# A change to a kernel

A Trainium2 kernel in raw Bass. Each change is traced through the code before it is run; then its result is given, and at the end why.

## The inputs

The reference program's inputs, by name, type and shape:

~~~text
x: float32 [32, 64, 256]
ctx_512: float32 [32, 1601, 64]
L0_xattn_Wq: float32 [256, 256]
L0_xattn_Wkv_expand: float32 [512, 64]
L0_xattn_Wout: float32 [256, 256]
L0_attn_Wq: float32 [256, 2048]
L0_attn_Wk: float32 [256, 512]
L0_attn_Wv: float32 [256, 512]
L0_attn_Wo: float32 [2048, 256]
L0_ffn_norm_w: float32 [256]
L0_ffn_w_gv: float32 [2048, 256]
L0_ffn_w_out: float32 [256, 1024]
~~~

## The kernel

This version passes the check below. Parts that the changes do not touch are left out, as marked.

~~~python
from contextlib import ExitStack
import numpy as np
import concourse.bass as bass
from concourse import mybir
F32 = mybir.dt.float32
F32R = mybir.dt.float32r
BF16 = mybir.dt.bfloat16
ALU = mybir.AluOpType
ACT = mybir.ActivationFunctionType
AX = mybir.AxisListType
ADD_ALL = bass.bass_isa.ReduceOp.add
P = 128
BATCH, SQ, D = 32, 64, 256
L = 64
ROWS = BATCH * SQ
TILES = ROWS // P
CT = 4
CHUNKS = TILES // CT
CR = CT * P
CB = CR // SQ
KD = D // P
XH, XD = 16, 16
OCT = 8
XV = XD + 1
# ... lines 25 to 27 left out
FH = 4 * D
FK = FH // P
# ... lines 30 to 34 left out
PIECE = 512
U = 4
AHEAD = 3
FACTORS = 3
def build(nc, x, ctxT, x_wqT, x_wkT, x_wvT, x_woutT, a_wq, a_wk, a_wv, a_wo, f_norm, f_wgvT, f_woutT,
          c_ident, c_causal, c_cosq, c_cosk, out):
    es = ExitStack()
    with es:
        def sb(name, shape, dt=F32):
            return es.enter_context(nc.sbuf_tensor(name, shape, dt))
        def sem(name):
            return es.enter_context(nc.semaphore(name))
        xres = sb("xres", [P, TILES, D])
# ... lines 48 to 53 stand in the diff
        round_bias = sb("round_bias", [P, 1])
        unround_bias = sb("unround_bias", [P, 1])
        bn = sb("bn", [P, CT, 6])
        mv_c = sb("mv_c", [P, CT, 2])
        carrier = sb("carrier", [P, 4 + CHUNKS])
        mv = sb("mv", [P, TILES, 2])
        veps = sb("veps", [P, 4, TILES])
# ... lines 61 to 71 left out
        wgv = sb("wgv", [P, KD, 2 * FH], BF16)
        wdown = sb("wdown", [P, FK, D], BF16)
        sc_sb = sb("sc_sb", [P, 2, 1024])
        pT_sb = sb("pT_sb", [P, 2, 1024])
        qT_sb = sb("qT_sb", [P, 1024])
        small = sb("small", [P, 8, 16])
        wabs = sb("wabs", [P, 2, CHUNKS])
        wtot = sb("wtot", [P, 2, CHUNKS])
# ... lines 80 to 82 left out
        with ExitStack() as p1:
            def sb1(name, shape, dt=F32):
                return p1.enter_context(nc.sbuf_tensor(name, shape, dt))
            xwq_hi = sb1("xwq_hi", [P, KD, D], F32R)
            xwq_lo = sb1("xwq_lo", [P, KD, D], F32R)
            xwk = sb1("xwk", [P, D])
            xwv = sb1("xwv", [P, D])
# ... lines 90 to 96 stand in the diff
            xoT = sb1("xoT", [P, KD, P])
        with ExitStack() as p2:
            def sb2(name, shape, dt=F32):
                return p2.enter_context(nc.sbuf_tensor(name, shape, dt))
# ... lines 101 to 107 left out
        with ExitStack() as p3:
            def sb3(name, shape, dt=F32):
                return p3.enter_context(nc.sbuf_tensor(name, shape, dt))
# ... lines 111 to 114 left out
        psum = es.enter_context(nc.psum_tensor("psum", [P, 8, 512], F32))
# ... lines 116 to 123 left out
        s_fpiece = sem("mlp_slice_loaded")
        s_zero = sem("constants_set")
        s_set_dve = sem("vector_set_up")
        s_split = sem("attention_weights_split")
        s_psplit = sem("pool_split_steps")
        s_abs = sem("mlp_weights_summed")
        s_tot = sem("mlp_weight_totals")
# ... lines 131 to 136 left out
        s_rstd = sem("rstd_ready")
        p1_hn = sem("p1_rows_normalised")
        p1_hT = sem("p1_rows_transposed")
        p1_hi = sem("p1_hT_hi_ready")
        p1_lo = sem("p1_hT_lo_ready")
        p1_q = sem("p1_q_projected")
        p1_k = sem("p1_k_projected")
        p1_v = sem("p1_v_projected")
        p1_qe = sem("p1_q_in_sbuf")
        p1_ke = sem("p1_k_in_sbuf")
        p1_kbd = sem("p1_block_diagonal_k_ready")
        p1_ve = sem("p1_v_in_sbuf")
        p1_s = sem("p1_scores_ready")
        p1_sm = sem("p1_scores_masked")
        p1_mx = sem("p1_max_ready")
        p1_sh = sem("p1_scores_shifted")
        p1_p = sem("p1_probs_ready")
        p1_pT = sem("p1_probs_transposed")
        p1_pe = sem("p1_probsT_in_sbuf")
        p1_o = sem("p1_pv_ready")
        p1_rc = sem("p1_sum_inverted")
        p1_on = sem("p1_o_normalised")
        p1_oT = sem("p1_o_transposed")
        p1_oe = sem("p1_oT_in_sbuf")
        p1_y = sem("p1_y_projected")
        p1_x = sem("p1_residual_updated")
# ... lines 163 to 208 left out
        qT1 = qT_sb[:, :].rearrange("p (m r) -> p m r", m=KD)
# ... lines 210 to 212 left out
        s2_sb = sc_sb[:, 0, CR:2 * CR]
        yT_sb = sc_sb[:, 1, :].rearrange("p (c r) -> p c r", c=KD)
        pT2 = pT_sb[:, :, :].rearrange("p g (t n) -> p g t n", t=CT)
        u_sb = hn
        ur_sb = stage[:, 0, :].rearrange("p (i d) -> p i d", i=2)
        ln_sb = stage[:, 1, :].rearrange("p (i d) -> p i d", i=2)
        def bank(i, n=1):
# ... lines 220 to 227 stand in the diff
            return [(c, i // 2 - 1, 2 * (i % 2) + k) for k in range(2)]
        def projected(c, i, first):
            if i < 4 and first:
                return [], []
            b, g = (c - 1, AG - 2 + i // 2) if i < 4 else (c, i // 2 - 2)
            h = GH * g + 2 * (i % 2)
            return ([(b, h), (b, h + 1)], []) if i == 3 else ([(b, h)], [(b, h + 1)])
# ... lines 235 to 242 stand in the diff
        fo_flat = f_woutT.rearrange("(p k) n -> p (k n)", p=P)
        wq_d, wk_d, wv_d, wo_d, gv_d, fo_d = (k_on_p(w) for w in (a_wq, a_wk, a_wv, a_wo, f_wgvT, f_woutT))
        def cols(dram, sbuf_list, k, n0):
            return dram[:, k, n0:n0 + PIECE], [t[:, k, n0:n0 + PIECE] for t in sbuf_list]
        att_pieces = [cols(wq_d, (wq_hi, wq_lo), k, n) for k in range(KD) for n in range(0, AH * AD, PIECE)]
        att_pieces += [cols(d, (wkv_hi[:, i], wkv_lo[:, i]), k, 0)
                       for i, d in enumerate((wk_d, wv_d)) for k in range(KD)]
# ... lines 250 to 255 left out
        N_ATT, N_MLP = len(att_pieces), len(mlp_pieces)
        def transpose(dst, src, idn):
            return nc.tensor.matmul(dst, src, idn, start=True, stop=True, is_transpose=True)
        block = es.enter_context(nc.Block())
        @block.sync
        def _(sp):
            for c in range(CHUNKS):
                sp.dma_start(xres[:, c * CT:(c + 1) * CT, :],
                             x_d[:, c * CT:(c + 1) * CT, :]).then_inc(s_x[c], 16)
            def load_piece(i):
                if i >= 2:
                    sp.wait_ge(s_pieceused, i - 1)
                dst, src = stage[:, i % 2, :], (att_pieces + mlp_pieces)[i][0]
# ... lines 269 to 285 stand in the diff
            sp.wait_ge(p1_x, TILES)
            sp.dma_start(norm_w[:, :], f_norm.to_broadcast([P, D])).then_inc(s_norm, 16)
            with sp.Fori(0, CHUNKS) as it:
                sp.wait_ge(p3_y, it * CT + CT)
                sp.dma_start(out_d[:, bass.ds(it * CT, CT), :],
                             xres[:, bass.ds(it * CT, CT), :]).then_inc(s_out, 16)
            sp.wait_ge(s_out, 16 * CHUNKS)
        @block.gpsimd
        def _(pool):
            pool.wait_ge(s_zero, 4)
            def inv_root(use, c, ready, n_uses=1):
                pool.wait_ge(s_mv, ready)
                sl = slice(c * CT, (c + 1) * CT)
                nc.gpsimd.tensor_tensor(rstd[:, use:use + n_uses, sl], veps[:, use:use + n_uses, sl],
                                        power[:, 0:n_uses * CT].rearrange("p (u t) -> p u t", u=n_uses),
                                        ALU.pow).then_inc(s_rstd, 1)
            def split(i):
                hi, lo = att_pieces[i][1]
                pool.wait_ge(s_piece[i % 2], 16 * (i // 2 + 1))
                nc.gpsimd.tensor_scalar(hi, stage[:, i % 2, :], 1.0, None, ALU.mult).then_inc(s_psplit, 1)
                pool.wait_ge(s_psplit, i + 1)
# ... lines 307 to 322 stand in the diff
                pool.wait_ge(s_piece[b], 16 * (n // 2 + 1))
                st = stage[:, b, :]
                nc.gpsimd.tensor_scalar(st, st, winv[:, which:which + 1], 1.0,
                                        ALU.mult, ALU.min).then_inc(s_pq, 1)
                pool.wait_ge(s_pq, 2 * i + 1)
                nc.gpsimd.tensor_scalar(st, st, -1.0, ROUND, ALU.max, ALU.add).then_inc(s_pq, 1)
                pool.wait_ge(s_pq, 2 * i + 2)
                nc.gpsimd.tensor_scalar(dst, st, -ROUND, None, ALU.add).then_inc(s_pieceused, 1)
# ... lines 331 to 333 left out
            for t in range(TILES):
# ... lines 335 to 338 left out
                nc.gpsimd.tensor_tensor(u_sb[:, t % U, :], u_sb[:, t % U, :], norm_w[:, :],
                                        ALU.mult).then_inc(p3_u, 1)
                nc.gpsimd.tensor_scalar(ln_sb[:, i, :], xres[:, t, :], mv[:, t, 0:1], rstd[:, 2, t:t + 1],
                                        ALU.subtract, ALU.mult).then_inc(p3_r, 1)
                pool.wait_ge(p3_r, 2 * t + 1)
                nc.gpsimd.tensor_tensor(xres[:, t, :], xres[:, t, :], ln_sb[:, i, :],
                                        ALU.add).then_inc(p3_r, 1)
        @block.scalar
        def _(act):
# ... lines 348 to 351 left out
            act.wait_ge(s_zero, 3)
            act.dma_start(xwk[0:L, :], x_wkT).then_inc(s_w1, 16)
            act.dma_start(xwv[0:L, :], x_wvT).then_inc(s_w1, 16)
            act.dma_start(xwout[:, :, :], k_on_p(x_woutT)).then_inc(s_w1, 16)
# ... lines 356 to 419 stand in the diff
            def v_front(c, j):
                act.wait_ge(p2_v, c * CT + j + 1)
                for e in range(2):
                    rows = slice(e * SQ, (e + 1) * SQ)
                    last = nc.scalar.copy(vpad[rows, e, j, :], psum[rows, j % 2, :])
                last.then_inc(p2_ve, 1)
# ... lines 426 to 430 left out
            def evacuate_yT(c):
                act.wait_ge(p2_y, c + 1)
                nc.scalar.copy(yT_sb[:, :, :], bank(6, 2)).then_inc(p2_ye, 1)
            def phase_2(c, first, more):
                for i in range(PAIRS):
                    act.wait_ge(p2_sT, c * PAIRS + i + 1)
                    nc.scalar.copy(sT_sb, bank(2)).then_inc(p2_se, 1)
# ... lines 438 to 444 left out
                    nc.scalar.copy(pT2[:, i // 2 % 2, :, (i % 2) * P:(i % 2 + 1) * P],
                                   bank(2).rearrange("p (t n) -> p t n", t=CT)).then_inc(p2_pe, 1)
# ... lines 447 to 451 left out
            act.wait_ge(p1_x, TILES)
# ... lines 453 to 521 left out
        def _(dve):
            nc.vector.memset(xwk[:, :], 0.0).then_inc(s_zero, 1)
            nc.vector.memset(xwv[:, :], 0.0).then_inc(s_zero, 1)
            nc.vector.memset(ctx_c[:, :], 0.0).then_inc(s_zero, 1)
            nc.vector.memset(power[:, :], -0.5).then_inc(s_zero, 1)
            nc.vector.memset(round_bias[:, :], ROUND)
            nc.vector.memset(unround_bias[:, :], -ROUND)
            nc.vector.memset(vbd[:, :, :, :, :], 0.0).then_inc(s_zero, 1)
            dve.wait_ge(s_zero, 5)
            nc.vector.memset(vbd[0:SQ, :, :, 0, XD:XV], 1.0)
# ... lines 532 to 538 stand in the diff
            nc.vector.tensor_tensor(xwq_lo[:, :, :], xwq_raw, f32(xwq_hi[:, :, :]),
                                    ALU.subtract).then_inc(s_set_dve, 1)
            def chunk_stats(use, first, n):
                for j in range(CT):
                    nc.vector.bn_stats(bn[:, j, :], xres[:, first + j, :]).then_inc(s_stat, 1)
                dve.wait_ge(s_stat, n * 2 * CT + CT)
                nc.vector.memset(carrier[:, 0:1], 0.0)
                for j in range(CT):
                    nc.vector.bn_aggr(mv_c[:, j, :], bn[:, j, :]).then_inc(s_stat, 1)
                dve.wait_ge(s_stat, (n + 1) * 2 * CT)
                last = nc.vector.tensor_scalar(veps[:, use, bass.ds(first, CT)], mv_c[:, :, 1],
                                               1.0, EPS, ALU.mult, ALU.add)
                if use == 2:
                    nc.vector.tensor_scalar(veps[:, 3, bass.ds(first, CT)], mv_c[:, :, 1],
                                            1.0 + EPS, EPS * EPS, ALU.mult, ALU.add)
                nc.vector.tensor_scalar(mv[:, bass.ds(first, CT), :], mv_c[:, :, :],
                                        1.0, None, ALU.mult).then_inc(s_mv, 1)
            def normalise(use, it, done):
                for j in range(CT):
                    nc.vector.tensor_scalar(hn[:, j, :], xres[:, it * CT + j, :],
                                            mv[:, it * CT + j, 0:1], rstd[:, use, bass.ds(it * CT + j, 1)],
                                            ALU.subtract, ALU.mult).then_inc(done, 1)
            def per_head(ap, n):
                return ap.unsqueeze(2).to_broadcast([P, ap.shape[1], n])
            def low_half(hi_ready, lo_ready, banks, c):
                dve.wait_ge(hi_ready, c + 1)
                nc.vector.tensor_tensor(hT_lo[:, :, :].rearrange("p k r -> p (k r)"), bank(banks, 2),
                                        f32(hT_hi[:, :, :]).rearrange("p k r -> p (k r)"),
                                        ALU.subtract).then_inc(lo_ready, 1)
            def v_front(c):
                dve.wait_ge(p1_v, c + 1)
                for e in range(2):
# ... lines 571 to 641 stand in the diff
            nc.vector.tensor_reduce(wmean[:, :], wtot[:, :, :], AX.X, ALU.add).then_inc(s_set_dve, 1)
            dve.wait_ge(s_set_dve, 5)
            for i, n in enumerate((2 * FH * D, FH * D)):
                last = nc.vector.tensor_scalar(wscale[:, i:i + 1], wmean[:, i:i + 1], 1.0 / n, 1e-5,
                                               ALU.mult, ALU.max)
            last.then_inc(s_set_dve, 1)
            dve.wait_ge(s_set_dve, 6)
            nc.vector.reciprocal(winv[:, :], wscale[:, :]).then_inc(s_scale, 1)
            def per_batch(cos):
                return cos[:, :].unsqueeze(1).to_broadcast([P, CB, SQ])
            def k_front(c, g):
                dve.wait_ge(p2_k, c * AG + g + 1)
                nc.vector.tensor_tensor(kT[:, g, :].rearrange("p (b k) -> p b k", b=CB),
                                        bank(g % 2).rearrange("p (b k) -> p b k", b=CB),
                                        per_batch(cosk), ALU.mult).then_inc(p2_ke, 1)
            def evacuate_q(c, h):
                dve.wait_ge(p2_q, c * AH + h + 1)
                nc.vector.tensor_tensor(qT2[:, h % 2, :, :],
                                        bank(h % 2).rearrange("p (b k) -> p b k", b=CB),
                                        per_batch(cosq), ALU.mult).then_inc(p2_qe, 1)
            def o_low(c, g, t):
                dve.wait_ge(p2_oh, (c * AG + g) * CT + t + 1)
                def rows(ap):
                    return ap[:, g % 2, :, t * P:(t + 1) * P].rearrange("p h (b q) -> p h b q", b=2)
                nc.vector.tensor_tensor(rows(oT_lo),
                                        bank(4 + t % 2).rearrange("p (b h q) -> p h b q", b=2, h=GH),
                                        f32(rows(oT_hi)), ALU.subtract).then_inc(p2_ol, 1)
            def update_residual(c, y_banks=6):
                dve.wait_ge(p2_yt, c + 1)
                for j in range(CT):
                    n = c * CT + j
                    nc.vector.tensor_tensor(xres[:, n, :], xres[:, n, :],
                                            psum[:, y_banks + j // 2, (j % 2) * D:(j % 2 + 1) * D],
                                            ALU.add).then_inc(p2_x, 1)
                dve.wait_ge(p2_x, c * CT + CT)
                nc.vector.memset(carrier[:, 2:3], 0.0)
                chunk_stats(2, c * CT, c + 2 * CHUNKS)
            def phase_2(c, first, more):
                s = s2_sb.rearrange("p (b k) -> p b k", b=CB)
                ps = bank(3).rearrange("p (b k) -> p b k", b=CB)
# ... lines 682 to 719 left out
            def phase_3(c, part):
# ... lines 721 to 755 left out
                for j in part:
                    n, f = c * CT + j, rowf[:, j % U, :]
                    rows, hid_rows = has(c, j + AHEAD), has(c, j)
# ... lines 759 to 782 left out
                    nc.vector.tensor_scalar(f[:, STEP + a:STEP + b], f[:, STEP + a:STEP + b], 1e-5, 1.0 / QB,
                                            ALU.max, ALU.mult).then_inc(p3_f, 1)
                    dve.wait_ge(p3_f, FACTORS * (n + AHEAD) + 1)
                    nc.vector.reciprocal(f[:, INV + a:INV + b], f[:, STEP + a:STEP + b]).then_inc(p3_f, 1)
                    nc.vector.tensor_tensor(f[:, WORTH + a:WORTH + b], f[:, STEP + a:STEP + b],
                                            wscale[:, a:b], ALU.mult).then_inc(p3_f, 1)
            dve.wait_ge(s_rstd, 2 * CHUNKS)
# ... lines 790 to 809 left out
        def _(pe):
# ... lines 811 to 814 left out
            def transpose_rows(c, banks, normalised, done):
                for j in range(CT):
                    pe.wait_ge(normalised, c * CT + j + 1)
                    for k in range(KD):
                        last = transpose(psum[:, banks + k, j * P:(j + 1) * P], hn[:, j, k * P:(k + 1) * P],
                                         ident[:, :])
                last.then_inc(done, 1)
            pe.wait_ge(s_const, 16 * 4)
# ... lines 823 to 841 stand in the diff
            def q_front(c):
                pe.wait_ge(p1_lo, c + 1)
                for m in range(KD):
                    ms = slice(m * P, (m + 1) * P)
                    for k in range(KD):
# ... lines 847 to 938 stand in the diff
                else:
                    pe.wait_ge(p2_lo, c + 1)
                gs = slice(g * AD, (g + 1) * AD)
                for k in range(KD):
                    last = three_passes(bank(g % 2), wkv_hi[:, 0, k, gs], wkv_lo[:, 0, k, gs],
                                        hT_hi[:, k, :], hT_lo[:, k, :], k)
                last.then_inc(p2_k, 1)
            def v_front(c, j):
                pe.wait_ge(p2_qe, c * AH + j + 3)
                rs = slice(j * P, (j + 1) * P)
                for k in range(KD):
                    last = three_passes(bank(j % 2), hT_hi[:, k, rs], hT_lo[:, k, rs],
                                        wkv_hi[:, 1, k, :], wkv_lo[:, 1, k, :], k)
                last.then_inc(p2_v, 1)
# ... lines 953 to 964 left out
            def attend(c, g, t):
                pe.wait_ge(p2_pe, c * PAIRS + 2 * g + 2)
                if g == 0 and t == 0:
                    pe.wait_ge(p2_ve, c * CT + CT)
                if t >= 2 or g >= 1:
                    pe.wait_ge(p2_ol, (c * AG + g) * CT + t - 1)
                for e in range(2):
                    last = nc.tensor.matmul(psum[:, 4 + t % 2, e * 2 * P:(e + 1) * 2 * P],
                                            vpad[:, e, t, g * AD:(g + 1) * AD], pT2[:, g % 2, t, :],
                                            start=True, stop=True, skip_group_check=True)
                last.then_inc(p2_o, 1)
# ... lines 976 to 991 left out
            def phase_2(c, first, more):
                for i in range(PAIRS):
# ... lines 994 to 998 left out
                    for b in range(CB):
                        last = nc.tensor.matmul(
                            psum[(b % 2) * SQ:(b % 2 + 1) * SQ, 2, (b // 2) * P:(b // 2 + 1) * P],
                            kT[:, i // 2, b * SQ:(b + 1) * SQ], qT2[:, :, b, :], start=True, stop=True,
                            skip_group_check=True)
# ... lines 1004 to 1072 left out
            def phase_3(c):
# ... lines 1074 to 1095 left out
                def transpose_hidden(o):
# ... lines 1097 to 1100 left out
                    else:
                        pe.wait_ge(p2_x, TILES)
# ... lines 1103 to 1115 left out
                for j in steps(c):
# ... lines 1117 to 1123 left out
                    if has(c, j - 1):
                        transpose_hidden(j - 1)
            phase_3(0)
            with pe.Fori(1, CHUNKS - 1) as it:
                phase_3(it)
            phase_3(CHUNKS - 1)
# ... lines 1130 to 1136 stand in the diff
    return {"c_ident": np.eye(P, dtype=f32), "c_causal": causal, "c_cosq": cos,
            "c_cosk": (cos * f32(2.0 * AD ** -0.5)).astype(f32)}
def kernel(x, ctx_512, L0_xattn_Wq, L0_xattn_Wkv_expand, L0_xattn_Wout, L0_attn_Wq, L0_attn_Wk, L0_attn_Wv,
           L0_attn_Wo, L0_ffn_norm_w, L0_ffn_w_gv, L0_ffn_w_out):
# ... lines 1141 to 1166 left out
~~~

## The check

Each version is built for the chip and then run in the instruction-level simulator with its race detector on. The run must end, and the outputs must be finite and agree with the reference within bounds. A version can fail by a data race, a semaphore race, a deadlock, NaN or inf, wrong values, a read of memory that it has not written, or a refusal by the build. The simulator fills memory that was never written with NaN and refuses most reads of bytes that still belong to an earlier tile.

## Change 1, to the kernel above

~~~diff
--- before.py
+++ after.py
@@ -48,6 +48,7 @@
         ident = sb("ident", [P, P])
         ident_bf = sb("ident_bf", [P, P], BF16)
         causal = sb("causal", [P, SQ])
+        causal_bf = sb("causal_bf", [P, OCT * SQ], BF16)
         cosq = sb("cosq", [P, SQ])
         cosk = sb("cosk", [P, SQ])
         power = sb("power", [P, 2 * CT])
@@ -90,7 +91,6 @@
             xwout = sb1("xwout", [P, KD, D])
             ctx_c = sb1("ctx_c", [P, CR])
             kraw = sb1("kraw", [P, KD, CR])
-            fstage = sb1("fstage", [P, PIECE])
             kbd = sb1("kbd", [P, KD, CB, OCT, SQ])
             vbd = sb1("vbd", [P, CB, OCT, 2, XV])
             on_sb = sb1("on_sb", [P, 2, D])
@@ -220,8 +220,12 @@
             return psum[:, i:i + n, :].rearrange("p b n -> p (b n)")
         def f32(ap):
             return ap.bitcast(F32)
+        w_slices = [wgv[:, 0, :].bitcast(F32)[:, 0:2 * PIECE],
+                    wdown[:, :, :].rearrange("p k n -> p (k n)").bitcast(F32)[:, 0:PIECE]]
         x_d = x.rearrange("(t p) c -> p t c", p=P)
         out_d = out.rearrange("(t p) c -> p t c", p=P)
+        def has(c, o):
+            return not isinstance(c, int) or 0 <= c * CT + o < TILES
         def attended(c, i, first):
             if i < 2:
                 return [] if first else [(c - 1, AG - 1, 2 * (i % 2) + k) for k in range(2)]
@@ -235,8 +239,6 @@
         def steps(c):
             peeled = isinstance(c, int)
             return range(-AHEAD - 1 if peeled and c == 0 else 0, CT + 2 if peeled and c == CHUNKS - 1 else CT)
-        def has(c, o):
-            return not isinstance(c, int) or 0 <= c * CT + o < TILES
         def k_on_p(w):
             return w.rearrange("(k p) n -> p k n", p=P)
         gv_flat = f_wgvT.rearrange("(p k) n -> p (k n)", p=P)
@@ -269,17 +271,31 @@
                 if len(src.shape) == 3:
                     dst = dst.rearrange("p (k n) -> p k n", k=src.shape[1])
                 sp.dma_start(dst, src).then_inc(s_piece[i % 2], 16)
-            for c in range(CHUNKS):
-                sp.wait_ge(p1_ke, c + 1)
-                if c == 0:
-                    sp.wait_ge(s_zero, 7)
+            def spread_k(c, half):
+                b0 = half * CB // 2
                 for h in range(OCT):
                     rows = slice(h * XD, (h + 1) * XD)
                     for m in range(KD):
-                        sp.dma_start(kbd[rows, m, :, h, :],
-                                     kraw[rows, m, :].rearrange("p (b k) -> p b k", b=CB)
+                        sp.dma_start(kbd[rows, m, b0:b0 + CB // 2, h, :],
+                                     kraw[rows, m, :].rearrange("p (b k) -> p b k", b=CB)[:, b0:b0 + CB // 2, :]
                                      ).then_inc(p1_kbd, 16)
-                for i in range(c * N_ATT // CHUNKS, (c + 1) * N_ATT // CHUNKS):
+            load_piece(0)
+            load_piece(1)
+            sp.wait_ge(p1_ke, 1)
+            sp.wait_ge(s_zero, 7)
+            spread_k(0, 0)
+            spread_k(0, 1)
+            for i in range(2, 5):
+                load_piece(i)
+            for c in range(1, CHUNKS):
+                sp.wait_ge(p1_ke, c + 1)
+                sp.wait_ge(p1_s, c * CT - 2)
+                spread_k(c, 0)
+                load_piece(5 * c)
+                load_piece(5 * c + 1)
+                sp.wait_ge(p1_s, c * CT)
+                spread_k(c, 1)
+                for i in range(5 * c + 2, 5 * c + 5):
                     load_piece(i)
             for i in range(N_ATT, N_ATT + N_MLP):
                 load_piece(i)
@@ -307,16 +323,17 @@
                 nc.gpsimd.tensor_tensor(lo, stage[:, i % 2, :], f32(hi), ALU.subtract).then_inc(s_pieceused, 1)
             inv_root(0, 0, 1)
             for c in range(CHUNKS):
-                for i in range(c * N_ATT // CHUNKS, (c + 1) * N_ATT // CHUNKS):
+                for i in range(5 * c, 5 * c + 5):
                     split(i)
-                if c + 1 < CHUNKS:
-                    inv_root(0, c + 1, 2 * c + 2)
-                if c + 1 == CHUNKS:
-                    pool.wait_ge(s_abs, 2 * CHUNKS)
-                    nc.gpsimd.partition_all_reduce(wtot[:, :, :].rearrange("p w c -> p (w c)"),
-                                                   wabs[:, :, :].rearrange("p w c -> p (w c)"),
-                                                   P, ADD_ALL).then_inc(s_tot, 1)
-                inv_root(1, c, min(2 * c + 3, 2 * CHUNKS))
+                    if i == 5 * c + 1 and c + 1 < CHUNKS:
+                        inv_root(0, c + 1, max(2 * c, 1) + 1)
+                    if i == 5 * c + 3 and c > 0:
+                        inv_root(1, c - 1, 2 * c + 1 + (c + 1 < CHUNKS))
+            pool.wait_ge(s_abs, 2 * CHUNKS)
+            nc.gpsimd.partition_all_reduce(wtot[:, :, :].rearrange("p w c -> p (w c)"),
+                                           wabs[:, :, :].rearrange("p w c -> p (w c)"),
+                                           P, ADD_ALL).then_inc(s_tot, 1)
+            inv_root(1, CHUNKS - 1, 2 * CHUNKS)
             pool.wait_ge(s_scale, 1)
             for i, (src, (dst,), which) in enumerate(mlp_pieces):
                 n, b = N_ATT + i, (N_ATT + i) % 2
@@ -356,64 +373,62 @@
             nc.scalar.preload_act_table(ACT.Exp)
             def load_ctx(c):
                 act.dma_start(ctx_c[0:L, :], ctxT[:, bass.ds(c * CR, CR)]).then_inc(s_ctx, 16)
-            def k_front(c):
+            def k_front(c, banks=2):
                 act.wait_ge(p1_k, c + 1)
-                nc.scalar.copy(kraw[:, :, :], bank(0, 2)).then_inc(p1_ke, 1)
+                nc.scalar.copy(kraw[:, :, :], bank(banks, 2)).then_inc(p1_ke, 1)
             def h_front(c):
                 act.wait_ge(p1_hT, c + 1)
                 nc.scalar.copy(hT_hi[:, :, :], bank(2, 2)).then_inc(p1_hi, 1)
             def q_front(c):
                 act.wait_ge(p1_q, c + 1)
                 nc.scalar.mul(qT_sb[:, :], bank(2, 2), XD ** -0.5).then_inc(p1_qe, 1)
-            def phase_1(it, more):
-                if more:
-                    act.wait_ge(p1_v, it + 1)
-                    load_ctx(it + 1)
-                act.wait_ge(p1_kbd, (it + 1) * KD * OCT * 16)
-                act.dma_start(kraw[:, :, :].rearrange("p k n -> p (k n)"),
-                              gv_flat[:, bass.ds(it * 2 * PIECE, 2 * PIECE)]).then_inc(s_fpiece, 16)
-                act.dma_start(fstage[:, :],
-                              fo_flat[:, bass.ds(it * PIECE, PIECE)]).then_inc(s_fpiece, 16)
-                def exp_scores(j):
-                    act.wait_ge(p1_sh, it * CT + j + 1)
+            def evacuate_probs(c, o):
+                act.wait_ge(p1_pT, c * CT + o + 1)
+                nc.scalar.copy(pT_sb[:, o % 2, :], bank(4, 2)).then_inc(p1_pe, 1)
+            def evacuate_oT(c, o):
+                act.wait_ge(p1_oT, c * CT + o + 1)
+                nc.scalar.copy(xoT[:, :, :], psum[:, 7, D:2 * D]).then_inc(p1_oe, 1)
+            def phase_1(c, more):
+                for j in range(CT):
+                    if has(c, j - 1):
+                        evacuate_probs(c, j - 1)
+                    act.wait_ge(p1_sh, c * CT + j + 1)
                     nc.scalar.activation(sc_sb[:, j % 2, :], sc_sb[:, j % 2, :],
                                          ACT.Exp).then_inc(p1_p, 1)
-                def evacuate_probs(j):
-                    act.wait_ge(p1_pT, it * CT + j + 1)
-                    nc.scalar.copy(pT_sb[:, j % 2, :], bank(4, 2)).then_inc(p1_pe, 1)
-                def evacuate_oT(j):
-                    act.wait_ge(p1_oT, it * CT + j + 1)
-                    nc.scalar.copy(xoT[:, :, :], psum[:, 7, D:2 * D]).then_inc(p1_oe, 1)
-                exp_scores(0)
-                evacuate_probs(0)
-                exp_scores(1)
-                evacuate_probs(1)
-                evacuate_oT(0)
-                act.wait_ge(s_fpiece, it * 32 + 32)
-                for i, w in enumerate((kraw[:, :, :].rearrange("p k n -> p (k n)"), fstage[:, :])):
-                    nc.scalar.activation(w, w, ACT.Abs,
-                                         accum_out=wabs[:, i, bass.ds(it, 1)]).then_inc(s_abs, 1)
-                exp_scores(2)
-                evacuate_probs(2)
-                if more:
-                    act.wait_ge(s_abs, it * 2 + 2)
-                    k_front(it + 1)
-                evacuate_oT(1)
-                exp_scores(3)
-                if more:
-                    h_front(it + 1)
-                evacuate_probs(3)
-                evacuate_oT(2)
-                if more:
-                    q_front(it + 1)
-                evacuate_oT(3)
+                    if j == 0:
+                        if has(c, -1):
+                            act.wait_ge(s_abs, c * 2)
+                        for w, flat in zip(w_slices, (gv_flat, fo_flat)):
+                            n = w.shape[1]
+                            act.dma_start(w, flat[:, bass.ds(c * n, n)]).then_inc(s_fpiece, 16)
+                    if j == 0 and more:
+                        act.wait_ge(p1_v, c + 1)
+                        load_ctx(c + 1)
+                    if j == 1 and more:
+                        act.wait_ge(p1_kbd, (c + 1) * KD * OCT * 2 * 16)
+                        k_front(c + 1)
+                    if j == 2 and more:
+                        h_front(c + 1)
+                    if j == 3 and more:
+                        q_front(c + 1)
+                    if has(c, j - 2):
+                        evacuate_oT(c, j - 2)
+                    if j == 1:
+                        act.wait_ge(s_fpiece, c * 32 + 32)
+                        for i, w in enumerate(w_slices):
+                            nc.scalar.activation(w, w, ACT.Abs,
+                                                 accum_out=wabs[:, i, bass.ds(c, 1)]).then_inc(s_abs, 1)
             load_ctx(0)
-            k_front(0)
+            k_front(0, banks=0)
             h_front(0)
             q_front(0)
-            with act.Fori(0, CHUNKS - 1) as it:
+            phase_1(0, True)
+            with act.Fori(1, CHUNKS - 1) as it:
                 phase_1(it, True)
             phase_1(CHUNKS - 1, False)
+            evacuate_probs(CHUNKS - 1, CT - 1)
+            evacuate_oT(CHUNKS - 1, CT - 2)
+            evacuate_oT(CHUNKS - 1, CT - 1)
             def h_front(c):
                 act.wait_ge(p2_hT, c + 1)
                 nc.scalar.copy(hT_hi[:, :, :], bank(0, 2)).then_inc(p2_hi, 1)
@@ -532,7 +547,9 @@
             nc.vector.memset(vbd[SQ:P, :, :, 1, XD:XV], 1.0).then_inc(s_zero, 1)
             nc.vector.memset(kbd[:, :, :, :, :], 0.0).then_inc(s_zero, 1)
             dve.wait_ge(s_const, 16 * 4)
-            nc.vector.tensor_copy(ident_bf[:, :], ident[:, :]).then_inc(s_set_dve, 1)
+            nc.vector.tensor_copy(ident_bf[:, :], ident[:, :])
+            nc.vector.tensor_copy(causal_bf[:, :].rearrange("p (h k) -> p h k", h=OCT),
+                                  causal[:, :].unsqueeze(1).to_broadcast([P, OCT, SQ])).then_inc(s_set_dve, 1)
             dve.wait_ge(s_w1, 16 * 4)
             nc.vector.tensor_copy(xwq_hi[:, :, :], xwq_raw).then_inc(s_set_dve, 1)
             dve.wait_ge(s_set_dve, 2)
@@ -571,71 +588,68 @@
                     rows = slice(e * SQ, (e + 1) * SQ)
                     last = nc.vector.tensor_copy(
                         vbd[rows, :, :, e, 0:XD],
-                        psum[rows, 0:2, :].rearrange("p c (b g v) -> p (c b) g v", b=CB // 2, g=OCT))
+                        psum[rows, 2:4, :].rearrange("p c (b g v) -> p (c b) g v", b=CB // 2, g=OCT))
                 last.then_inc(p1_ve, 1)
-            def phase_1(it, more):
-                def softmax_shift(j):
-                    n, i = it * CT + j, j % 2
+            def normalise_o(c, o):
+                n, i = c * CT + o, o % 2
+                pv = psum[:, 6, 0:XH * XV].rearrange("p (h v) -> p h v", h=XH)
+                dve.wait_ge(p1_o, n + 1)
+                nc.vector.reciprocal(small[:, 2 + i, :], pv[:, :, XD]).then_inc(p1_rc, 1)
+                dve.wait_ge(p1_rc, n + 1)
+                nc.vector.tensor_tensor(on_sb[:, i, :].rearrange("p (h v) -> p h v", h=XH),
+                                        pv[:, :, 0:XD], per_head(small[:, 2 + i, :], XD),
+                                        ALU.mult).then_inc(p1_on, 1)
+            def add_cross(c, o):
+                n = c * CT + o
+                dve.wait_ge(p1_y, n + 1)
+                nc.vector.tensor_tensor(xres[:, n, :], xres[:, n, :], psum[:, 7, 0:D],
+                                        ALU.add).then_inc(p1_x, 1)
+            def new_rows_stats(c, n):
+                dve.wait_ge(p1_x, c * CT + CT)
+                nc.vector.memset(carrier[:, 1:2], 0.0)
+                chunk_stats(1, c * CT, n)
+            def phase_1(c, more):
+                first = not has(c, -1)
+                for j in range(CT):
+                    n, i = c * CT + j, j % 2
                     s = sc_sb[:, i, :].rearrange("p (h k) -> p h k", h=XH)
-                    ps = bank(2 * i, 2).rearrange("p (h k) -> p h k", h=XH)
+                    ps = bank(0, 2).rearrange("p (h k) -> p h k", h=XH)
                     dve.wait_ge(p1_s, n + 1)
-                    nc.vector.tensor_tensor(s, ps, causal[:, :].unsqueeze(1).to_broadcast([P, XH, SQ]),
-                                            ALU.add).then_inc(p1_sm, 1)
-                    dve.wait_ge(p1_sm, n + 1)
-                    nc.vector.tensor_reduce(small[:, i, :], s, AX.X, ALU.max).then_inc(p1_mx, 1)
+                    nc.vector.tensor_reduce(small[:, i, :], ps, AX.X, ALU.max).then_inc(p1_mx, 1)
                     dve.wait_ge(p1_mx, n + 1)
-                    nc.vector.tensor_tensor(s, s, per_head(small[:, i, :], SQ),
+                    nc.vector.tensor_tensor(s, ps, per_head(small[:, i, :], SQ),
                                             ALU.subtract).then_inc(p1_sh, 1)
-                def normalise_o(j):
-                    n, i = it * CT + j, j % 2
-                    o = psum[:, 6, 0:XH * XV].rearrange("p (h v) -> p h v", h=XH)
-                    dve.wait_ge(p1_o, n + 1)
-                    nc.vector.reciprocal(small[:, 2 + i, :], o[:, :, XD]).then_inc(p1_rc, 1)
-                    dve.wait_ge(p1_rc, n + 1)
-                    nc.vector.tensor_tensor(on_sb[:, i, :].rearrange("p (h v) -> p h v", h=XH),
-                                            o[:, :, 0:XD], per_head(small[:, 2 + i, :], XD),
-                                            ALU.mult).then_inc(p1_on, 1)
-                def update_residual(j):
-                    n = it * CT + j
-                    dve.wait_ge(p1_y, n + 1)
-                    nc.vector.tensor_tensor(xres[:, n, :], xres[:, n, :], psum[:, 7, 0:D],
-                                            ALU.add).then_inc(p1_x, 1)
-                softmax_shift(0)
-                softmax_shift(1)
-                if more:
-                    chunk_stats(0, it * CT + CT, 2 * it + 1)
-                normalise_o(0)
-                softmax_shift(2)
-                normalise_o(1)
-                update_residual(0)
-                softmax_shift(3)
-                if more:
-                    dve.wait_ge(s_rstd, 2 * it + 2)
-                    normalise(0, it + 1, p1_hn)
-                normalise_o(2)
-                update_residual(1)
-                if more:
-                    low_half(p1_hi, p1_lo, 2, it + 1)
-                normalise_o(3)
-                update_residual(2)
-                if more:
-                    v_front(it + 1)
-                update_residual(3)
-                dve.wait_ge(p1_x, it * CT + CT)
-                nc.vector.memset(carrier[:, 1:2], 0.0)
-                chunk_stats(1, it * CT, 2 * it + 2 if more else 2 * CHUNKS - 1)
+                    if j == 0 and more:
+                        chunk_stats(0, c * CT + CT, 1 if first else 2 * c)
+                    if j == 2 and more:
+                        low_half(p1_hi, p1_lo, 2, c + 1)
+                    if has(c, j - 1):
+                        normalise_o(c, j - 1)
+                    if j == 0:
+                        v_front(c)
+                    if has(c, j - 2):
+                        add_cross(c, j - 2)
+                    if j == 1 and not first:
+                        new_rows_stats(c - 1, 2 * c + 1 if more else 2 * c)
+                    if j == 1 and more:
+                        dve.wait_ge(s_rstd, 2 if first else 2 * c + 1)
+                        normalise(0, c + 1, p1_hn)
             dve.wait_ge(s_x[0], 16)
             chunk_stats(0, 0, 0)
             dve.wait_ge(s_rstd, 1)
             normalise(0, 0, p1_hn)
             low_half(p1_hi, p1_lo, 2, 0)
-            v_front(0)
             for c in range(1, CHUNKS):
                 dve.wait_ge(s_x[c], 16)
                 nc.vector.memset(carrier[:, 4 + c:5 + c], 0.0)
-            with dve.Fori(0, CHUNKS - 1) as it:
+            phase_1(0, True)
+            with dve.Fori(1, CHUNKS - 1) as it:
                 phase_1(it, True)
             phase_1(CHUNKS - 1, False)
+            normalise_o(CHUNKS - 1, CT - 1)
+            add_cross(CHUNKS - 1, CT - 2)
+            add_cross(CHUNKS - 1, CT - 1)
+            new_rows_stats(CHUNKS - 1, 2 * CHUNKS - 1)
             nc.vector.memset(vpad[SQ:P, 0, :, :], 0.0)
             nc.vector.memset(vpad[0:SQ, 1, :, :], 0.0).then_inc(s_set_dve, 1)
             dve.wait_ge(s_tot, 1)
@@ -823,19 +837,18 @@
             pe.wait_ge(s_set_dve, 3)
             pe.wait_ge(s_zero, 6)
             pe.wait_ge(s_w1, 16 * 4)
-            def k_front(c):
+            def k_front(c, banks=2):
                 pe.wait_ge(s_ctx, c * 16 + 16)
                 for m in range(KD):
-                    last = nc.tensor.matmul(bank(m), xwk[:, m * P:(m + 1) * P], ctx_c[:, :],
+                    last = nc.tensor.matmul(bank(banks + m), xwk[:, m * P:(m + 1) * P], ctx_c[:, :],
                                             start=True, stop=True)
                 last.then_inc(p1_k, 1)
             def v_front(c):
-                pe.wait_ge(p1_ke, c + 1)
                 w_par = xwv[:, :].rearrange("p (g e v) -> p e g v", e=2, v=XD)
                 for b in range(CB):
                     for e in range(2):
                         last = nc.tensor.matmul(
-                            psum[e * SQ:(e + 1) * SQ, b // 4, (b % 4) * P:(b % 4 + 1) * P],
+                            psum[e * SQ:(e + 1) * SQ, 2 + b // 4, (b % 4) * P:(b % 4 + 1) * P],
                             ctx_c[:, b * SQ:(b + 1) * SQ], w_par[:, e, :, :], start=True, stop=True,
                             skip_group_check=True)
                 last.then_inc(p1_v, 1)
@@ -847,92 +860,95 @@
                         last = three_passes(bank(2 + m), xwq_hi[:, k, ms], xwq_lo[:, k, ms],
                                             hT_hi[:, k, :], hT_lo[:, k, :], k)
                 last.then_inc(p1_q, 1)
-            def phase_1(it, more):
-                def scores(j):
+            def transpose_probs(c, o):
+                n = c * CT + o
+                pe.wait_ge(p1_p, n + 1)
+                if has(c, o - 1):
+                    pe.wait_ge(p1_pe, n)
+                for g in range(OCT):
+                    last = transpose(psum[:, 4 + g // 4, (g % 4) * P:(g % 4 + 1) * P],
+                                     sc_sb[:, o % 2, g * P:(g + 1) * P], ident[:, :])
+                last.then_inc(p1_pT, 1)
+            def attend(c, o):
+                n = c * CT + o
+                pe.wait_ge(p1_pe, n + 1)
+                if o == 0:
+                    pe.wait_ge(p1_ve, c + 1)
+                if has(c, o - 1):
+                    pe.wait_ge(p1_on, n)
+                for g in range(OCT):
+                    for e in range(2):
+                        last = nc.tensor.matmul(
+                            psum[e * SQ:(e + 1) * SQ, 6, g * 2 * XV:(g + 1) * 2 * XV],
+                            pT_sb[:, o % 2, g * P + e * SQ:g * P + (e + 1) * SQ],
+                            vbd[:, 2 * (o % CT) + e, g, :, :].rearrange("p e v -> p (e v)"),
+                            start=True, stop=True, skip_group_check=True)
+                last.then_inc(p1_o, 1)
+            def transpose_o(c, o):
+                n = c * CT + o
+                pe.wait_ge(p1_on, n + 1)
+                if has(c, o - 1):
+                    pe.wait_ge(p1_x, n)
+                for k in range(KD):
+                    last = transpose(psum[:, 7, D + k * P:D + (k + 1) * P],
+                                     on_sb[:, o % 2, k * P:(k + 1) * P], ident[:, :])
+                last.then_inc(p1_oT, 1)
+            def project(c, o):
+                pe.wait_ge(p1_oe, c * CT + o + 1)
+                for k in range(KD):
+                    last = nc.tensor.matmul(psum[:, 7, 0:D], xoT[:, k, :], xwout[:, k, :],
+                                            start=k == 0, stop=k == KD - 1)
+                last.then_inc(p1_y, 1)
+            def phase_1(c, more):
+                for j in range(CT):
+                    n = c * CT + j
                     if j == 0:
-                        pe.wait_ge(p1_qe, it + 1)
-                        pe.wait_ge(p1_kbd, (it + 1) * KD * OCT * 16)
-                        pe.wait_ge(p1_ve, it + 1)
-                    if j >= 2:
-                        pe.wait_ge(p1_sm, it * CT + j - 1)
+                        pe.wait_ge(p1_qe, c + 1)
+                    if j % 2 == 0:
+                        pe.wait_ge(p1_kbd, c * KD * OCT * 2 * 16 + (j // 2 + 1) * KD * OCT * 16)
+                    if has(c, j - 1):
+                        pe.wait_ge(p1_sh, n)
                     for m in range(KD):
+                        nc.tensor.matmul(bank(m), ident_bf[:, :], causal_bf[:, :], start=True, stop=False,
+                                         skip_group_check=True)
                         for e in range(2):
                             b = 2 * j + e
                             last = nc.tensor.matmul(
-                                psum[e * SQ:(e + 1) * SQ, 2 * (j % 2) + m, :], qT1[:, m, b * SQ:(b + 1) * SQ],
-                                kbd[:, m, b, :, :].rearrange("p h k -> p (h k)"), start=True, stop=True,
+                                psum[e * SQ:(e + 1) * SQ, m, :], qT1[:, m, b * SQ:(b + 1) * SQ],
+                                kbd[:, m, b, :, :].rearrange("p h k -> p (h k)"), start=False, stop=True,
                                 skip_group_check=True)
                     last.then_inc(p1_s, 1)
-                def transpose_probs(j):
-                    pe.wait_ge(p1_p, it * CT + j + 1)
-                    if j >= 1:
-                        pe.wait_ge(p1_pe, it * CT + j)
-                    for g in range(OCT):
-                        last = transpose(psum[:, 4 + g // 4, (g % 4) * P:(g % 4 + 1) * P],
-                                         sc_sb[:, j % 2, g * P:(g + 1) * P], ident[:, :])
-                    last.then_inc(p1_pT, 1)
-                def attend(j):
-                    pe.wait_ge(p1_pe, it * CT + j + 1)
-                    for g in range(OCT):
-                        for e in range(2):
-                            b = 2 * j + e
-                            last = nc.tensor.matmul(
-                                psum[e * SQ:(e + 1) * SQ, 6, g * 2 * XV:(g + 1) * 2 * XV],
-                                pT_sb[:, j % 2, g * P + e * SQ:g * P + (e + 1) * SQ],
-                                vbd[:, b, g, :, :].rearrange("p e v -> p (e v)"), start=True, stop=True,
-                                skip_group_check=True)
-                    last.then_inc(p1_o, 1)
-                def transpose_o(j):
-                    pe.wait_ge(p1_on, it * CT + j + 1)
-                    if j >= 1:
-                        pe.wait_ge(p1_x, it * CT + j)
-                    for k in range(KD):
-                        last = transpose(psum[:, 7, D + k * P:D + (k + 1) * P],
-                                         on_sb[:, j % 2, k * P:(k + 1) * P], ident[:, :])
-                    last.then_inc(p1_oT, 1)
-                def project(j):
-                    pe.wait_ge(p1_oe, it * CT + j + 1)
-                    for k in range(KD):
-                        last = nc.tensor.matmul(psum[:, 7, 0:D], xoT[:, k, :], xwout[:, k, :],
-                                                start=k == 0, stop=k == KD - 1)
-                    last.then_inc(p1_y, 1)
-                scores(0)
-                scores(1)
-                transpose_probs(0)
-                attend(0)
-                scores(2)
-                transpose_probs(1)
-                transpose_o(0)
-                attend(1)
-                project(0)
-                scores(3)
-                transpose_probs(2)
-                if more:
-                    pe.wait_ge(p1_sm, it * CT + 3)
-                    k_front(it + 1)
-                transpose_o(1)
-                attend(2)
-                project(1)
-                if more:
-                    pe.wait_ge(p1_sm, it * CT + 4)
-                    transpose_rows(it + 1, 2, p1_hn, p1_hT)
-                transpose_probs(3)
-                if more:
-                    v_front(it + 1)
-                transpose_o(2)
-                attend(3)
-                project(2)
-                if more:
-                    q_front(it + 1)
-                transpose_o(3)
-                project(3)
-            k_front(0)
+                    if has(c, j - 1):
+                        transpose_probs(c, j - 1)
+                    if j == 0:
+                        v_front(c)
+                    if j == 1 and more:
+                        pe.wait_ge(p1_ve, c + 1)
+                        k_front(c + 1)
+                    if j == 2 and more:
+                        pe.wait_ge(p1_ke, c + 2)
+                        transpose_rows(c + 1, 2, p1_hn, p1_hT)
+                    if j == 3 and more:
+                        q_front(c + 1)
+                    if has(c, j - 2):
+                        transpose_o(c, j - 2)
+                    if has(c, j - 1):
+                        attend(c, j - 1)
+                    if has(c, j - 2):
+                        project(c, j - 2)
+            k_front(0, banks=0)
             transpose_rows(0, 2, p1_hn, p1_hT)
-            v_front(0)
             q_front(0)
-            with pe.Fori(0, CHUNKS - 1) as it:
+            phase_1(0, True)
+            with pe.Fori(1, CHUNKS - 1) as it:
                 phase_1(it, True)
             phase_1(CHUNKS - 1, False)
+            transpose_probs(CHUNKS - 1, CT - 1)
+            transpose_o(CHUNKS - 1, CT - 2)
+            attend(CHUNKS - 1, CT - 1)
+            project(CHUNKS - 1, CT - 2)
+            transpose_o(CHUNKS - 1, CT - 1)
+            project(CHUNKS - 1, CT - 1)
             def k_front(c, g):
                 if g >= 2:
                     pe.wait_ge(p2_ke, c * AG + g - 1)
@@ -1130,7 +1146,7 @@
 def _constants():
     f32 = np.float32
     keys, parts = np.arange(SQ), np.arange(P)
-    causal = np.where(keys[None, :] <= (parts % SQ)[:, None], f32(0), np.finfo(f32).min).astype(f32)
+    causal = np.where(keys[None, :] <= (parts % SQ)[:, None], 0.0, -(2.0 - 2.0 ** -7) * 2.0 ** 127).astype(f32)
     inv = (f32(1.0) / f32(10000.0) ** (np.arange(0, AD, 2, dtype=f32) / f32(AD))).astype(f32)
     freqs = keys.astype(f32)[None, :] * np.concatenate([inv, inv])[:, None]
     cos = np.cos(freqs).astype(f32)
~~~

### Trace

1. The diff, in order.
 - `causal_bf` is added, [P, 512] BF16, 1 KiB per partition. `fstage` (2 KiB) goes from phase 1.
 - `w_slices` are F32 views of `wgv` and `wdown`. `has` moves up.
 - SP: kbd is filled in two halves by `spread_k`, all counted on `p1_kbd`, with waits on `p1_s` and pieces interleaved.
 - Pool: five splits per chunk, with new `s_mv` counts.
 - ACT, DVE and PE: phase 1 becomes a pipeline across chunks. Scores use banks 0-1; k, v, h and q use banks 2-3; probabilities use 4-5; PV uses 6; bank 7 holds o and y.
 - The mask enters by a bf16 matmul, and the causal constant becomes the largest finite bf16.

2. Is the mask legal and finite? `ident_bf` times `causal_bf` has `start=True` over all 128 partitions and 512 columns of one bank. The two score matmuls, on partition halves, then add with `start=False`. The Trainium skill says first_mm clears the bits over the bank and quadrants and later matmuls add, so the sum is right. The mask is about -3.39e38; adding a moderate score or subtracting the row maximum stays finite, and exp gives 0. `causal_bf` is written before the DVE increment that brings `s_set_dve` towards 3, which PE awaits. Closed.

3. Are the views sound? FH = 1024, so `wgv[:, 0, :]` has 2048 bf16, 1024 F32, equal to 2*PIECE. `wdown` flat is 8*256 = 2048 bf16, 1024 F32, of which 512 are taken. DMA writes them, ACT waits `s_fpiece` c*32+32, and the next load waits `s_abs` c*2. Pool writes the final weights only after `s_scale`, which follows the totals. Closed.

4. Do the statistics counts agree? DVE order: n=0, then 1 in chunk 0, then 2c and 2c+1 in chunks 1 and 2, 6 in chunk 3 and 7 at the end. `s_mv` is n+1. Pool asks 2 at c=0; 3 and 4 at c=1; 5 and 6 at c=2; 7 at c=3; finally 8. `s_rstd` then gives chunk 1 at 2, chunk 2 at 3, chunk 3 at 5, matching `2 if first else 2 * c + 1`. All agree.

5. Are banks 2-3 reused safely? `v_front(c)` on PE follows `p1_qe` c+1, so q is out. `k_front(c+1)` waits `p1_ve` c+1, `transpose_rows` waits `p1_ke` c+2, and `q_front` waits `p1_lo`, which comes after both DVE and ACT read hT. Each writer has a wait for the preceding readers.

6. Banks 0-1 wait `p1_sh` n, after both DVE reads. Banks 4-5 wait `p1_pe` n. Bank 6 waits `p1_on` n. In bank 7 `transpose_o` waits `p1_x` n, and `project` waits `p1_oe`. For chunk 0, k sat in banks 0-1; `p1_qe` 1 comes after ACT's `k_front(0, banks=0)` copy. No bank is open.

7. Is a buffer overwritten early? `sc_sb[j%2]` is rewritten after `p1_s` n+1; PE issues `transpose_probs(j-2)` before `scores(j)`, and the skill says matmuls complete in program order. `vbd` is rewritten after `normalise_o(c, -1)` saw `p1_o` for the last attend of the earlier chunk. For o=-1 the index `2 * (o % CT) + e` gives 6 and 7, as it should. `kraw` is rewritten only after `p1_kbd` (c+1)*512, everything issued so far, so that wait is exact.

8. Can it deadlock? A middle trip, c=1: SP waits `p1_ke` 2 (ACT, chunk 0, j=1) and `p1_s` 2, spreads half 0, loads pieces 5 and 6 (needing `s_pieceused` 4 and 5), waits `p1_s` 4, and spreads half 1. Pool reaches split(4) with `s_mv` 2, met in chunk 0. PE needs half 0 at j=0 and half 1 at j=2, both issued by then. DVE at j=1 needs `p1_x` 4, given by `add_cross(1, -1)`, whose project PE issues at j=1. No cycle appears.

9. Is kbd free when overwritten? Half 0 holds batches 0-3, scores j=0 and 1. `p1_s` 4c-2 marks scores(c-1, 1) done. Half 1 waits 4c. The write-after-read side closes.

10. Is kbd filled when read? KD*OCT = 16 DMAs per half, 256 counts per half. PE: `pe.wait_ge(p1_kbd, c * KD * OCT * 2 * 16 + (j // 2 + 1) * KD * OCT * 16)`, so 256 at c=0, j=0 and 512 at j=2. SP issues `spread_k(0, 0)` and `spread_k(0, 1)` with nothing between them. All 32 DMAs are in flight on one semaphore, 512 counts in all. Can counts from half 1 make up the 256? The skill's DMA page says completion is not FIFO per issuing engine, and warns that when DMAs in flight share a semaphore, a wait for the earlier one can be passed by the later one's engine completions. It adds that for HWDGE the sequencer posts the share of unused engines at once; here each DMA has 16 partitions by 4 batches by 64 keys, so it uses all 16 engines and has no such share, but the engines finish independently, so the engine split does not rescue the order.
 So 256 can be reached with a half 0 transfer still outstanding, and scores(0, 0) then read kbd bytes not yet landed.

11. Is the steady state the same? For c=1, half 1 is issued once `p1_s` reaches 4, which is the last score of chunk 0. PE then waits 512+256 before scores(1, 0). Nothing in SP waits for half 0 to land before issuing half 1, so 768 can again be met by a mixture. The wait at j=2, for 512 more than the chunk's base, covers all issued counts: half 0 of chunk c+1 needs `p1_s` 4(c+1)-2, that is scores(c, 1), and also `p1_ke` c+2, which ACT posts only after its own wait for (c+1)*512. So the fault is the j=0 wait alone.

12. In the old code each wait for `p1_kbd` named the full total issued, so no mixture was possible; splitting the count into halves removed that property. SBUF cannot be totalled from the printed lines; permanent growth is 1 KiB, with 2 KiB freed in phase 1.

13. Weighing. Everything else examined closes. The j=0 wait on `p1_kbd` is a partial count on a semaphore with more increments outstanding, from the very first trip. Different increments can meet it; the accompanying unordered read of kbd is its consequence. The forecast is a semaphore race, with a reported data race on kbd as the next most likely form.

Verdict before the run: it fails with a semaphore race (chance of passing: 10 in 100).

### Result

The version failed with a semaphore race.

~~~text
SemaphoreRace: PE (I-3295) waits for semaphore $135 p1_block_diagonal_k_ready >= 256, which can be met by SP (I-60) (incremented it to 16), SP (I-61) (incremented it to 32), SP (I-62) (incremented it to 48), SP (I-63) (incremented it to 64), SP (I-64) (incremented it to 80), SP (I-65) (incremented it to 96), SP (I-66) (incremented it to 112), SP (I-67) (incremented it to 128), SP (I-68) (incremented it to 144), SP (I-69) (incremented it to 160), SP (I-70) (incremented it to 176), SP (I-71) (incremented it to 192), SP (I-72) (incremented it to 208), SP (I-73) (incremented it to 224), SP (I-74) (incremented it to 240), SP (I-75) (incremented it to 256) and also by SP (I-63) (incremented it to 64), SP (I-64) (incremented it to 80), SP (I-65) (incremented it to 96), SP (I-66) (incremented it to 112), SP (I-67) (incremented it to 128), SP (I-68) (incremented it to 144), SP (I-69) (incremented
~~~

## Trying a fix

Step 10 found it: PE (I-3295) is the `p1_kbd` wait for 256, SP I-60 to I-75 are half 0's 16 DMAs, and the second list, which is cut, starts at I-63. Half 1 must be issued only after half 0 has landed; one wait in `spread_k` covers every chunk.

~~~diff
--- before.py
+++ after.py
@@ -274,4 +274,6 @@
             def spread_k(c, half):
                 b0 = half * CB // 2
+                if half:
+                    sp.wait_ge(p1_kbd, (2 * c + 1) * KD * OCT * 16)
                 for h in range(OCT):
                     rows = slice(h * XD, (h + 1) * XD)
~~~

Half 1 of chunk c now starts after `p1_kbd` reaches 512c + 256, the number PE awaits at j=0, so its increments are ordered after the counted ones. At that point SP has issued exactly that total, so its own wait is exact and needs only DMAs already in flight: no new cycle. Half 0 of the next chunk stays behind ACT's full-count wait. No memory or semaphore is added. The remaining risk is a fault hidden behind the first, likely in left-out lines. Chance of passing: 84 in 100.

The patched version passed the check.

The pass confirms the semaphore race is gone and no second fault shows in the simulator; the patched version was not run on a chip. The patch cures the fault. "Half 1 must be issued only after half 0 has landed" is too strong: a semaphore per half, with PE and ACT waiting on them, would also do. The patch gives up the overlap of the two halves' transfers, and SP's later pieces queue behind the wait.

## Why change 1 failed

The message gives the rule: a wait must not be met by different increments. An increment that a wait does not count is safe if ordered after the wait or after the increments it counted. Before the change, PE and ACT waited for the full total, and the next chunk's spread came behind `p1_ke`, which ACT posted after its wait.

A chip could be harmed: the Trainium skill's DMA page says completion is not FIFO per issuing engine and that DMAs sharing a semaphore can satisfy a wait meant for an earlier one, so scores could read `kbd` bytes not yet landed (not run).

The trace in hindsight. The forecast was right, and step 10 decided it. The message confirms the wait of the first trip; step 11's later trips were not reported. Step 11's "768 can again be met by a mixture" holds: chunk 1's half 1 follows `sp.wait_ge(p1_s, c * CT)`, that is 4, already met when PE stands at scores(1, 0). Step 9 holds: `p1_s` 4c-2 is scores(c-1, 1). Step 12's "permanent growth is 1 KiB" recounts as 512 bf16 elements, 1024 bytes. The patched version's pass bears out, in the simulator only, the closing of the doubts over bank reuse, `s_mv` counts and deadlock in steps 3 to 9.

To carry over. When a batch of DMAs counted on one semaphore is split so that a wait names only part of the total, check that the rest cannot be issued before that wait is passed or the counted part has landed; otherwise let the wait name the full total issued, let the issuer wait between the parts, or give each part its own semaphore.
